# Early loading of the query-projection weights and block inputs, moved from the start of each projection to the end of the previous one

A Trainium2 kernel in Tile, reviewed for correctness before it was run.

## The reference

~~~python
import numpy as np
import jax
import jax.numpy as jnp
def _softmax(x, axis=-1):
    return jax.nn.softmax(x, axis=axis)
def _gelu(x):
    return jax.nn.gelu(x, approximate=True)
def _silu(x):
    return jax.nn.silu(x)
def _sigmoid(x):
    return jax.nn.sigmoid(x)
def _layernorm(x, axis=-1, eps=1e-05):
    m = jnp.mean(x, axis=axis, keepdims=True)
    v = jnp.var(x, axis=axis, keepdims=True)
    return (x - m) / jnp.sqrt(v + eps)
def _scatter_add(tgt, idx, src, axis=0):
    return tgt.at[idx].add(src)
def _segment_sum(src, seg, n):
    return jax.ops.segment_sum(src, seg, n)
kernel_name = 'mk_seq_postln_d1_jaxref_r4_66ff6c'
def setup_inputs(seed: int=0):
    np.random.seed(seed)
    _w = jnp.asarray
    def _L0_attn_setup():
        import jax, jax.numpy as jnp
        import numpy as np
        HID = 512
        H = 16
        QLR = 384
        KVLR = 128
        DN = 128
        DR = 64
        DV = 128
        DQ = DN + DR
        B = 2
        S = 512
        THETA = 10000.0
        EPS = 1e-06
        def rms_norm(x, w, eps=EPS):
            x32 = x.astype(jnp.float32)
            var = jnp.mean(x32 * x32, axis=-1, keepdims=True)
            return (w * (x32 * jax.lax.rsqrt(var + eps))).astype(x.dtype)
        def rotate_half(x):
            x1, x2 = jnp.split(x, 2, axis=-1)
            return jnp.concatenate((-x2, x1), axis=-1)
        def rope_tables(seq_len, dim, base=THETA):
            inv_freq = 1.0 / base ** (jnp.arange(0, dim, 2, dtype=jnp.float32) / dim)
            t = jnp.arange(seq_len, dtype=jnp.float32)
            freqs = jnp.outer(t, inv_freq)
            emb = jnp.concatenate((freqs, freqs), -1)
            return (jnp.cos(emb), jnp.sin(emb))
        key = jax.random.key(seed)
        ks = jax.random.split(key, 8)
        sd = lambda fan_in: 1.0 / np.sqrt(fan_in)
        return {'hidden_states': jax.random.normal(ks[0], (B, S, HID), jnp.float32), 'w_qa': jax.random.normal(ks[1], (QLR, HID), jnp.float32) * sd(HID), 'q_a_ln_w': jnp.ones((QLR,), jnp.float32), 'w_qb': jax.random.normal(ks[2], (H * DQ, QLR), jnp.float32) * sd(QLR), 'w_kva': jax.random.normal(ks[3], (KVLR + DR, HID), jnp.float32) * sd(HID), 'kv_a_ln_w': jnp.ones((KVLR,), jnp.float32), 'w_kvb': jax.random.normal(ks[4], (H * (DN + DV), KVLR), jnp.float32) * sd(KVLR), 'w_o': jax.random.normal(ks[5], (HID, H * DV), jnp.float32) * sd(H * DV)}
    _L0_attn_in = _L0_attn_setup()
    def _L0_ffn_setup():
        import jax, jax.numpy as jnp
        import numpy as np
        key = jax.random.key(seed)
        k1, k2, k3, k4 = jax.random.split(key, 4)
        B, S, D_IN, D_OUT = (4, 1024, 512, 512)
        x = jax.random.normal(k1, (B, S, D_IN), dtype=jnp.float32)
        weight = jax.random.normal(k2, (D_OUT, D_IN), dtype=jnp.float32) * 0.02
        scale_weight = jax.random.uniform(k3, (D_OUT,), dtype=jnp.float32, minval=0.5, maxval=1.5)
        bias = jax.random.normal(k4, (D_OUT,), dtype=jnp.float32) * 0.02
        return {'x': x, 'weight': weight, 'scale_weight': scale_weight, 'bias': bias}
    _L0_ffn_in = _L0_ffn_setup()
    _d = {'L0_attn_hidden_states': _L0_attn_in['hidden_states'], 'L0_attn_w_qa': _L0_attn_in['w_qa'], 'L0_attn_q_a_ln_w': _L0_attn_in['q_a_ln_w'], 'L0_attn_w_qb': _L0_attn_in['w_qb'], 'L0_attn_w_kva': _L0_attn_in['w_kva'], 'L0_attn_kv_a_ln_w': _L0_attn_in['kv_a_ln_w'], 'L0_attn_w_kvb': _L0_attn_in['w_kvb'], 'L0_attn_w_o': _L0_attn_in['w_o'], 'L0_ffn_weight': _L0_ffn_in['weight'], 'L0_ffn_scale_weight': _L0_ffn_in['scale_weight'], 'L0_ffn_bias': _L0_ffn_in['bias']}
    _x0 = _d['L0_attn_hidden_states']
    _d['L0_attn_hidden_states'] = jax.random.normal(jax.random.fold_in(jax.random.key(seed), 1), (1, 2048, 512), dtype=_x0.dtype)
    del _x0
    return _d
def reference(L0_attn_hidden_states, L0_attn_w_qa, L0_attn_q_a_ln_w, L0_attn_w_qb, L0_attn_w_kva, L0_attn_kv_a_ln_w, L0_attn_w_kvb, L0_attn_w_o, L0_ffn_weight, L0_ffn_scale_weight, L0_ffn_bias):
    def _L0_attn_ref(hidden_states, w_qa, q_a_ln_w, w_qb, w_kva, kv_a_ln_w, w_kvb, w_o):
        import jax, jax.numpy as jnp
        import numpy as np
        HID = 512
        H = 16
        QLR = 384
        KVLR = 128
        DN = 128
        DR = 64
        DV = 128
        DQ = DN + DR
        B = 2
        S = 512
        THETA = 10000.0
        EPS = 1e-06
        def rms_norm(x, w, eps=EPS):
            x32 = x.astype(jnp.float32)
            var = jnp.mean(x32 * x32, axis=-1, keepdims=True)
            return (w * (x32 * jax.lax.rsqrt(var + eps))).astype(x.dtype)
        def rotate_half(x):
            x1, x2 = jnp.split(x, 2, axis=-1)
            return jnp.concatenate((-x2, x1), axis=-1)
        def rope_tables(seq_len, dim, base=THETA):
            inv_freq = 1.0 / base ** (jnp.arange(0, dim, 2, dtype=jnp.float32) / dim)
            t = jnp.arange(seq_len, dtype=jnp.float32)
            freqs = jnp.outer(t, inv_freq)
            emb = jnp.concatenate((freqs, freqs), -1)
            return (jnp.cos(emb), jnp.sin(emb))
        b, s, _ = hidden_states.shape
        scale = DQ ** (-0.5)
        cos, sin = rope_tables(s, DR)
        cq = rms_norm(hidden_states @ w_qa.T, q_a_ln_w)
        q = (cq @ w_qb.T).reshape(b, s, H, DQ).transpose(0, 2, 1, 3)
        q_nope, q_pe = (q[..., :DN], q[..., DN:])
        q_pe = q_pe * cos + rotate_half(q_pe) * sin
        ckv = hidden_states @ w_kva.T
        k_pe = ckv[..., KVLR:].reshape(b, s, 1, DR).transpose(0, 2, 1, 3)
        k_pe = k_pe * cos + rotate_half(k_pe) * sin
        ckv_l = rms_norm(ckv[..., :KVLR], kv_a_ln_w)
        kv = (ckv_l @ w_kvb.T).reshape(b, s, H, DN + DV).transpose(0, 2, 1, 3)
        k_nope, v = (kv[..., :DN], kv[..., DN:])
        q_full = jnp.concatenate([q_nope, q_pe], axis=-1)
        k_full = jnp.concatenate([k_nope, jnp.broadcast_to(k_pe, (b, H, s, DR))], axis=-1)
        scores = jnp.einsum('bhqd,bhkd->bhqk', q_full, k_full) * scale
        causal = jnp.triu(jnp.ones((s, s), dtype=bool), k=1)
        scores = jnp.where(causal, -jnp.inf, scores)
        attn = jax.nn.softmax(scores.astype(jnp.float32), axis=-1).astype(q_full.dtype)
        out = jnp.einsum('bhqk,bhkd->bhqd', attn, v)
        out = out.transpose(0, 2, 1, 3).reshape(b, s, H * DV)
        return out @ w_o.T
    def _L0_ffn_ref(x, weight, scale_weight, bias):
        import jax, jax.numpy as jnp
        import numpy as np
        w = weight * scale_weight[:, None]
        out = jnp.einsum('bsi,oi->bso', x, w) + bias
        return out
    x = L0_attn_hidden_states
    x = _layernorm(x + _L0_attn_ref(x, L0_attn_w_qa, L0_attn_q_a_ln_w, L0_attn_w_qb, L0_attn_w_kva, L0_attn_kv_a_ln_w, L0_attn_w_kvb, L0_attn_w_o), axis=-1)
    x = _layernorm(x + _L0_ffn_ref(x, L0_ffn_weight, L0_ffn_scale_weight, L0_ffn_bias), axis=-1)
    return x
_drawn_inputs = setup_inputs
def setup_inputs(seed=0):
    import zlib
    import numpy as np
    out = dict(_drawn_inputs(seed))
    spreads = {'L0_attn_q_a_ln_w': (1.0, 0.6), 'L0_attn_kv_a_ln_w': (1.0, 0.2)}
    factors = {'L0_ffn_bias': 3.389}
    for name, (base, spread) in spreads.items():
        noise = np.random.default_rng([zlib.crc32(name.encode()), seed]).standard_normal(out[name].shape)
        drawn = base * np.exp(spread * noise) if base else spread * noise
        out[name] = jnp.asarray(drawn.astype(out[name].dtype))
    for name, factor in factors.items():
        out[name] = (out[name] * factor).astype(out[name].dtype)
    return out
~~~

## The kernel before

This version passed the check below.

~~~python
import math
from contextlib import ExitStack
import concourse.bass as bass
import concourse.tile as tile
from concourse import mybir
from concourse._compat import with_exitstack
from concourse.masks import make_identity
F16 = mybir.dt.float16
BF16 = mybir.dt.bfloat16
F32 = mybir.dt.float32
F32R = mybir.dt.float32r
AF = mybir.ActivationFunctionType
ALU = mybir.AluOpType
AX = mybir.AxisListType
PSUM = bass.MemoryType.PSUM
DRAM = bass.MemoryType.DRAM
P = 128
S = 2048
HID = 512
H = 16
LT = 3
KT = 4
NB = 4
QB = 512
NPAIR = H // 2
SM_SCALE = 192 ** -0.5
V_UP = 1024.0
P_UP = 16384.0
NEG = -1.0e30
def chunks(nk):
    if nk <= 512:
        return [[(0, max(nk, 256))]]
    if nk <= 1024:
        return [[(0, nk // 2), (nk // 2, nk // 2)]]
    if nk == 1152:
        return [[(0, 384), (384, 384)], [(768, 384)]]
    r = nk - 1024
    if r <= 512:
        return [[(0, 512), (512, 512)], [(1024, r)]]
    return [[(0, 512), (512, 512)], [(1024, r // 2), (1024 + r // 2, r // 2)]]
@with_exitstack
def mla_block(ctx: ExitStack, tc: tile.TileContext, a, out):
    nc = tc.nc
    dram = ctx.enter_context(tc.tile_pool(name="dram", bufs=1, space=DRAM))
    const = ctx.enter_context(tc.tile_pool(name="const", bufs=1))
    small = ctx.enter_context(tc.tile_pool(name="small", bufs=6))
    def move(queue, dst, src):
        queue.dma_start(dst.bitcast(F32), src.bitcast(F32))
    def split(ps, h, l, scale=None):
        if scale is None:
            nc.scalar.activation(h, ps, AF.Copy)
            nc.vector.tensor_tensor(l, ps, h.bitcast(F32), ALU.subtract)
        else:
            nc.scalar.activation(h, ps, AF.Copy, scale=scale)
            nc.vector.scalar_tensor_tensor(l, ps, scale, h.bitcast(F32), ALU.mult, ALU.subtract)
    cq_d = [dram.tile([P, 2, LT, QB], F32R, name=f"cq_d{b}") for b in range(NB)]
    wq_d = [dram.tile([P, 2, LT, 512], F32R, name=f"wq_d{g}") for g in range(4)]
    wpe_d = [dram.tile([P, 2, LT, 256], F32R, name=f"wpe_d{g}") for g in range(4)]
    wvo_d = [dram.tile([P, 2, 2, HID], F32R, name=f"wvo_d{p}") for p in range(NPAIR)]
    pe_d = [dram.tile([2, 2, P, QB], F32R, name=f"pe_d{g}") for g in range(2)]
    ot_d = [[dram.tile([P, 4, 256], F32, name=f"ot_d{b}_{p}") for p in range(NPAIR)] for b in range(NB)]
    ident = const.tile([P, P], F32, name="ident")
    make_identity(nc, ident)
    identb = const.tile([P, P], BF16, name="identb")
    nc.vector.tensor_copy(identb, ident)
    maskb = const.tile([P, P], BF16, name="maskb")
    nc.gpsimd.dma_start(maskb, a["mask"])
    ones = const.tile([P, 1], F32, name="ones")
    nhalf = const.tile([P, 4], F32, name="nhalf")
    nc.vector.memset(nhalf, -0.5)
    nc.scalar.activation(ones, nhalf[:, 0:1], AF.Copy, scale=-2.0)
    qln = const.tile([P, LT], F32, name="qln")
    nc.scalar.dma_start(qln, a["qln"])
    kvln = const.tile([P, 1], F32, name="kvln")
    nc.scalar.dma_start(kvln, a["kvln"])
    kvln_o = const.tile([P, 1], F32, name="kvln_o")
    nc.vector.tensor_scalar_mul(kvln_o, kvln, 1.0 / (V_UP * P_UP))
    rq = const.tile([P, S // P], F32, name="rq")
    ctx_kv = ctx.enter_context(ExitStack())
    kv = ctx_kv.enter_context(tc.tile_pool(name="kv", bufs=1))
    Kn = kv.tile([P, 2, S], F32R, name="Kn")
    Kp = kv.tile([P, 2, S], F32R, name="Kp")
    V = [kv.tile([P, 2, 4, P], F16, name=f"V{b}") for b in range(NB)]
    with tc.tile_pool(name="ps_w", bufs=1, space=PSUM) as ps_w:
        ramp = V[3][:, 0].rearrange("p t d -> p (t d)")
        nc.vector.memset(ramp, 0.0)
        idle = ps_w.tile([P, 512], F32, name="idle")
        for _ in range(10):
            nc.tensor.matmul(idle, ramp[:, :P], ramp, start=True, stop=True)
    blk = ctx.enter_context(tc.tile_pool(name="blk", bufs=2, side="right"))
    ctx_p = ctx.enter_context(ExitStack())
    prj = ctx_p.enter_context(tc.tile_pool(name="prj", bufs=1, side="right"))
    psum = {}
    ctx_a = ctx.enter_context(ExitStack())
    psum["m"] = ctx_a.enter_context(tc.tile_pool(name="ps_m0", bufs=4, space=PSUM, side="right"))
    psum["s"] = ctx_a.enter_context(tc.tile_pool(name="ps_s0", bufs=2, space=PSUM))
    blk0 = ctx_a.enter_context(tc.tile_pool(name="blk0", bufs=2))
    pa = ctx_a.enter_context(tc.tile_pool(name="pa", bufs=1))
    pa2 = ctx_a.enter_context(tc.tile_pool(name="pa2", bufs=2))
    def split_tile(raw, n, name, step):
        h = pa.tile([P, KT, n], F32R, name=f"{name}_h")
        l = pa.tile([P, KT, n], F32R, name=f"{name}_l")
        for i in range(0, KT, step):
            split(raw[:, i : i + step], h[:, i : i + step], l[:, i : i + step])
        return h, l
    def weights_q(g, direct=None):
        if direct is None:
            wk = pa.tile([P, 4, P], F32, tag="wk", name=f"wk{g}")
            nc.scalar.dma_start(wk, a["wk"][:, 4 * g : 4 * g + 4])
        else:
            wk = direct[2]
        for lt in range(LT):
            sc = qln[:, lt : lt + 1]
            if direct is None:
                raw = pa2.tile([P, 256], F32, tag="wraw", name=f"rpe{g}_{lt}", bufs=4)
                nc.scalar.dma_start(raw, a["wpe"][:, lt, g])
            else:
                raw = direct[4][:, lt]
            if direct is None:
                to = pa2.tile([P, 2, 256], F32R, tag="st", name=f"wpst{g}_{lt}")
            else:
                to = direct[1][:, :, lt]
            split(raw, to[:, 0], to[:, 1], sc)
            move(nc.sync, wpe_d[g][:, :, lt], to)
        for lt in range(LT):
            sc = qln[:, lt : lt + 1]
            if direct is None:
                raw = pa2.tile([P, 4, P], F32, tag="wraw", name=f"wqb{g}_{lt}", bufs=4)
                nc.scalar.dma_start(raw, a["wqb"][g, :, lt])
            else:
                raw = direct[3][:, lt]
            ps = psum["m"].tile([P, 512], F32, tag="m", name=f"ps_wq{g}_{lt}")
            for j in range(4):
                nc.tensor.matmul(ps[:, j * P : (j + 1) * P], raw[:, j, :], wk[:, j, :], start=True, stop=True)
            st = pa2.tile([P, 2, 512], F32R, tag="st", name=f"wst{g}_{lt}")
            if direct is None:
                split(ps, st[:, 0], st[:, 1], sc)
                move(nc.sync, wq_d[g][:, :, lt], st)
            else:
                to = direct[0][:, :, lt]
                split(ps[:, :256], to[:, 0], to[:, 1], sc)
                split(ps[:, 256:], st[:, 0, 256:], st[:, 1, 256:], sc)
                move(nc.sync, wq_d[g][:, :, lt, :256], to)
                move(nc.sync, wq_d[g][:, :, lt, 256:], st[:, :, 256:])
            yield
    def weights_o(pool):
        def load(h):
            wv = pool.tile([P, P], F32, tag="wv", name=f"wv{h}")
            state["queue"].dma_start(wv, a["wv"][:, h])
            wo = pool.tile([P, HID], F32, tag="wo", name=f"wo{h}")
            state["queue"].dma_start(wo, a["wo"][:, h])
            return wv, wo
        raw = load(0)
        for h in range(H):
            wv, wo = raw
            if h + 1 < H:
                raw = load(h + 1)
            ps = psum["m"].tile([P, 512], F32, tag="m", name=f"ps_wo{h}")
            nc.tensor.matmul(ps, wv, wo, start=True, stop=True)
            st = pool.tile([P, 2, HID], F32R, tag="st", name=f"wost{h}", bufs=1)
            split(ps, st[:, 0], st[:, 1], kvln_o)
            put_off(wvo_d[h // 2][:, :, h % 2].bitcast(F32), st.bitcast(F32))
            yield
    def rsqrt(dst, ms, n, eps):
        t = small.tile([P, 4], F32, tag="rs", name="rs_t")
        nc.gpsimd.tensor_scalar_add(t[:, :n], ms, eps)
        nc.gpsimd.tensor_tensor(dst, t[:, :n], nhalf[:, :n], ALU.pow)
    def project_x(hb, wkv, wqa, direct=None, raws=None):
        b, o = hb // 2, (hb % 2) * 256
        half = slice(o, o + 256)
        xh = pa2.tile([P, KT, 256], F32R, tag="xh", name=f"xh{hb}")
        xl = pa2.tile([P, KT, 256], F32R, tag="xl", name=f"xl{hb}")
        for kt in range(0, KT, 2):
            if raws is None:
                xr = pa2.tile([P, 2, 256], F32, tag="wraw", name=f"xr{hb}_{kt}", bufs=4)
                nc.scalar.dma_start(xr, a["xT"][hb, :, kt : kt + 2])
            else:
                xr = raws[:, kt : kt + 2]
            split(xr, xh[:, kt : kt + 2], xl[:, kt : kt + 2])
        csk = pa.tile([P, 2, 2, 64], F32, tag="csk", name=f"csk{hb}")
        nc.scalar.dma_start(csk, a["csk"][hb])
        yield
        flip = []
        for i in range(2):
            ps = psum["m"].tile([P, 512], F32, tag="m", name=f"ps_kv{hb}_{i}")
            cols = slice(i * P, (i + 1) * P)
            n = 0
            for kt in range(KT):
                for x_, w_ in ((xh, wkv[0]), (xh, wkv[1]), (xl, wkv[0])):
                    nc.tensor.matmul(ps[:, :256], x_[:, kt, cols], w_[:, kt, :], start=n == 0, stop=n == 11)
                    n += 1
            junk = pa2.tile([P, P], F32, tag="junk", name="junk")
            ms = small.tile([P, 1], F32, tag="ms", name="ms")
            nc.scalar.activation(junk, ps[:, :P], AF.Square, scale=P ** -0.5, accum_out=ms)
            rot = pa2.tile([P, 2, 64], F32, tag="rot", name="rot")
            nc.vector.tensor_tensor(
                rot, ps[:, P:256].rearrange("p (a d) -> p a d", a=2), csk[:, i], ALU.mult
            )
            rk = small.tile([P, 2], F32, tag="rk", name="rk")
            rsqrt(rk[:, 0:1], ms, 1, 1e-6)
            nk = pa2.tile([P, P], F32, tag="nk", name="nk")
            nc.vector.tensor_scalar(nk, ps[:, :P], rk[:, 0:1], None, ALU.mult)
            kp = pa2.tile([P, 2, 64], F32, tag="kp", name="kp")
            for d in range(2):
                nc.gpsimd.tensor_tensor(kp[:, d, :], rot[:, 0, :], rot[:, 1, :], ALU.add)
            t = 2 * (hb % 2) + i
            vh, vl = V[b][:, 0, t, :], V[b][:, 1, t, :]
            nc.scalar.activation(vh, nk, AF.Copy, scale=V_UP)
            nc.vector.scalar_tensor_tensor(vl, nk, V_UP, vh, ALU.mult, ALU.subtract)
            flip.append((nk, kp))
            if i:
                query_norms()
            yield
        acc = pa2.tile([P, 256], F32, tag="acc", name=f"acc{hb}")
        for lt in range(LT):
            ps = psum["m"].tile([P, 512], F32, tag="m", name=f"ps_cq{hb}_{lt}")
            n = 0
            for kt in range(KT):
                for w_, x_ in ((wqa[0], xh), (wqa[0], xl), (wqa[1], xh)):
                    nc.tensor.matmul(
                        ps[:, :256], w_[:, kt, lt * P : (lt + 1) * P], x_[:, kt, :], start=n == 0, stop=n == 11
                    )
                    n += 1
            if direct is None:
                st = pa2.tile([P, 2, 256], F32R, tag="st", name=f"cqst{hb}_{lt}")
                split(ps[:, :256], st[:, 0], st[:, 1])
                move(nc.sync, cq_d[b][:, :, lt, half], st)
            else:
                split(ps[:, :256], direct[:, 0, lt, half], direct[:, 1, lt, half])
            sq = pa2.tile([P, 256], F32, tag="sq", bufs=1, name=f"sq{hb}_{lt}") if lt else acc
            nc.scalar.activation(sq, ps[:, :256], AF.Square, scale=(LT * P) ** -0.5)
            if lt:
                nc.vector.tensor_tensor(acc, acc, sq, ALU.add)
            if lt == 1:
                pt = psum["m"].tile([P, 2, 2, P], F32, tag="m", name=f"ps_kt{hb}")
                for i, (nk, kp) in enumerate(flip):
                    nc.tensor.transpose(pt[:, 0, i, :], nk, ident)
                    nc.tensor.transpose(pt[:, 1, i, :], kp.rearrange("p a d -> p (a d)"), ident)
                cols = slice(hb * 256, (hb + 1) * 256)
                for k_, K in ((0, Kn), (1, Kp)):
                    split(pt[:, k_].rearrange("p a c -> p (a c)"), K[:, 0, cols], K[:, 1, cols])
            yield
        norms.append((hb, acc))
    norms = []
    def query_norms():
        while norms:
            hb, acc = norms.pop()
            ps = psum["m"].tile([P, 512], F32, tag="m", name=f"ps_rq{hb}")
            for t in range(2):
                nc.tensor.matmul(ps[:, t : t + 1], acc[:, t * P : (t + 1) * P], ones, start=True, stop=True)
            msq = small.tile([P, 2], F32, tag="msq", name="msq")
            nc.vector.tensor_copy(msq, ps[:, :2])
            rc = rq[:, 2 * hb : 2 * hb + 2]
            rsqrt(rc, msq, 2, 1e-6)
            nc.gpsimd.tensor_scalar_mul(rc, rc, SM_SCALE)
    state = {"queue": nc.gpsimd}
    later = []
    def put_off(dst, src, n=0):
        if state["queue"] is nc.gpsimd:
            nc.gpsimd.dma_start(dst, src)
        else:
            later.append([n, dst, src])
    def put_in(all=False):
        kept = []
        for n, dst, src in later:
            if n == 0 or all:
                nc.sync.dma_start(dst, src)
            else:
                kept.append([n - 1, dst, src])
        later[:] = kept
    def load_block(b):
        cq = prj.tile([P, 2, LT, QB], F32R, tag="cq", name=f"cq{b}")
        if b:
            move(state["queue"], cq, cq_d[b])
        cs = prj.tile([P, 2, QB], F32, tag="cs", name=f"cs{b}")
        (state["queue"] if b else nc.sync).dma_start(cs, a["csq"][b])
        state["cq"], state["cs"] = cq, cs
    def project_pe(b, g, direct=None):
        w = prj.tile([P, 2, LT, 256], F32R, tag="wpe", name=f"wpe{b}_{g}") if direct is None else direct
        if direct is None:
            move(state["queue"], w, wpe_d[g])
        cq, cs = state["cq"], state["cs"]
        prod = prj.tile([P, 2, 2, QB], F32, tag="prod", name=f"prod{b}_{g}")
        for x in range(2):
            ps = psum["m"].tile([P, QB], F32, tag="m", name=f"ps_pe{b}_{g}_{x}")
            n = 0
            for lt in range(LT):
                for i, k in ((0, 0), (0, 1), (1, 0)):
                    nc.tensor.matmul(
                        ps, w[:, i, lt, x * P : (x + 1) * P], cq[:, k, lt, :], start=n == 0, stop=n == 8
                    )
                    n += 1
            for k in range(2):
                nc.vector.tensor_tensor(prod[:, k, x, :], ps, cs[:, k ^ x, :], ALU.mult)
            yield
        rp, tp = prod[:, 0], prod[:, 1]
        eng = nc.vector if (b, g) == (0, 0) else nc.gpsimd
        eng.tensor_tensor(rp[:, 0, :], rp[:, 0, :], rp[:, 1, :], ALU.subtract)
        eng.tensor_tensor(rp[:, 1, :], tp[:, 0, :], tp[:, 1, :], ALU.add)
        ph = prj.tile([P, 2, QB], F32R, tag="ph", name=f"ph{b}_{g}")
        pl = tp.bitcast(F32R)
        nc.scalar.activation(ph, rp, AF.Copy)
        if b:
            nc.vector.tensor_tensor(pl, rp, ph.bitcast(F32), ALU.subtract)
        pe = blk.tile([P, 4, QB], F32R, tag="pe", name=f"pe{b}_{g}")
        if b == 0 or (b, g) == (1, 0):
            for j in range(4):
                q = slice(32 * j, 32 * j + 32)
                for x in range(2):
                    nc.scalar.activation(pe[32 * x : 32 * x + 32, j, :], rp[q, x, :], AF.Copy)
                    (nc.gpsimd if (b, g) == (0, 0) and j % 2 else nc.vector).tensor_tensor(
                        pe[64 + 32 * x : 96 + 32 * x, j, :], rp[q, x, :], ph[q, x, :].bitcast(F32), ALU.subtract
                    )
        else:
            for i, src in enumerate((ph, pl)):
                put_off(pe_d[g % 2][i].rearrange("x p n -> p x n").bitcast(F32), src.bitcast(F32))
            for i in range(2):
                for x in range(2):
                    r0 = 64 * i + 32 * x
                    put_off(
                        pe[r0 : r0 + 32].bitcast(F32),
                        pe_d[g % 2][i, x].rearrange("(j r) n -> r j n", j=4).bitcast(F32),
                        1,
                    )
        state["pe", b, g] = pe
    def project_nope(b, p, direct=None):
        w = prj.tile([P, 2, LT, 256], F32R, tag="wq", name=f"wq{b}_{p}") if direct is None else direct
        c0 = (p % 2) * 256
        if direct is None:
            move(state["queue"], w, wq_d[p // 2][:, :, :, c0 : c0 + 256])
        cq = state["cq"]
        qn = blk.tile([P, 2, 2, QB], F32R, tag="qn", name=f"qn{b}_{p}")
        for j in range(2):
            ps = psum["m"].tile([P, QB], F32, tag="m", name=f"ps_qn{b}_{p}_{j}")
            n = 0
            for lt in range(LT):
                for i, k in ((0, 0), (0, 1), (1, 0)):
                    nc.tensor.matmul(
                        ps, w[:, i, lt, j * P : (j + 1) * P], cq[:, k, lt, :], start=n == 0, stop=n == 8
                    )
                    n += 1
            split(ps, qn[:, 0, j, :], qn[:, 1, j, :], kvln)
            if j == 1:
                state["qn", b, p] = qn
            yield
    def project(b, p):
        if p == 0:
            load_block(b)
        if p % 2 == 0:
            yield from project_pe(b, p // 2)
        yield from project_nope(b, p)
    def score(ps, c0, w, b, p, j, qt, masked):
        qs = slice(qt * P, (qt + 1) * P)
        qn = state["qn", b, p]
        pe = state["pe", b, p // 2]
        qh, ql = qn[:, 0, j, qs], qn[:, 1, j, qs]
        qp = pe[:, 2 * (p % 2) + j, qs]
        by_product = b == 0 or b == 3 and j == 0
        ops = [(qh, Kn, 0), (qh, Kn, 1), (ql, Kn, 0), (qp, Kp, 0), (qp, Kp, 1)]
        n = 0
        for lhs, K, i in ops:
            nc.tensor.matmul(ps[:, :w], lhs, K[:, i, c0 : c0 + w], start=n == 0, stop=n == 4)
            if n == 1 and masked is not None and by_product:
                nc.tensor.matmul(ps[:, masked : masked + P], identb, maskb, start=False, stop=False)
            n += 1
        if masked is not None and not by_product:
            dg = ps[:, masked : masked + P]
            nc.vector.tensor_tensor(dg, dg, maskb, ALU.add)
    def head_scores(pool, b, p, j, qt, nk, prev):
        t = 4 * b + qt
        r = rq[:, t : t + 1]
        cks = chunks(nk)
        nt = len(cks)
        neg = small.tile([P, 2], F32, tag="neg", name="neg")
        tiles = []
        for ti, ck in enumerate(cks):
            if b == 2 and ti == 1:
                ps = psum["t"].tile([P, 1, 512], F32, tag="t", name=f"s{b}_{p}_{qt}_{j}_{ti}", bufs=2)
            else:
                ps = psum["s"].tile(
                    [P, 2, 512], F32, tag="s", name=f"s{b}_{p}_{qt}_{j}_{ti}", bufs=2 if b == 2 else 3
                )
            w = ck[0][1]
            for ci, (c0, w) in enumerate(ck):
                d = nk - P - c0
                score(ps[:, ci, :], c0, w, b, p, j, qt, d if 0 <= d < w else None)
            v = ps[:, : len(ck), :w]
            if ti == nt - 1 == 0:
                next(prev, None)
            nc.vector.tensor_reduce(neg[:, ti : ti + 1], v, axis=AX.XY, op=ALU.max, negate=True)
            tiles.append((v, ck[0][0], len(ck), w))
            if ti < nt - 1:
                next(prev, None)
                next(prev, None)
        bias = small.tile([P, 1], F32, tag="bias", name="bias")
        if nt == 1:
            nc.vector.tensor_scalar(bias, neg[:, 0:1], r, None, ALU.mult)
        else:
            nc.vector.tensor_scalar(bias, neg[:, 0:1], neg[:, 1:2], r, ALU.min, ALU.mult)
        for _ in prev:
            pass
        pr = pool.tile([P, nk], F32, tag="pr", name=f"pr{b}_{p}_{qt}_{j}")
        sums = small.tile([P, 2], F32, tag="sums", name="sums")
        for ti, (v, c0, n, w) in enumerate(tiles):
            nc.scalar.activation(
                pr[:, c0 : c0 + n * w].rearrange("p (a c) -> p a c", a=n),
                v,
                AF.Exp,
                bias=bias,
                scale=r,
                accum_out=sums[:, ti : ti + 1],
            )
        inv = small.tile([P, 1], F32, tag="inv", name="inv")
        if nt == 1:
            nc.vector.tensor_scalar(inv, sums[:, 0:1], 1.0 / P_UP, None, ALU.mult)
        else:
            nc.vector.tensor_scalar(inv, sums[:, 0:1], sums[:, 1:2], 1.0 / P_UP, ALU.add, ALU.mult)
        nc.vector.reciprocal(inv, inv)
        return pr, inv
    def head_probs(pool, b, p, j, qt, nk, PT, pr, inv):
        hl = pool.tile([P, 2, nk], F16, tag="hl", name=f"hl{b}_{p}_{qt}_{j}")
        step = nk if nk <= 1024 else nk // 2
        cuts = [slice(c, c + step) for c in range(0, nk, step)]
        for c in cuts:
            nc.scalar.activation(hl[:, 0, c], pr[:, c], AF.Copy, scale=inv)
        yield
        for c in cuts:
            nc.vector.scalar_tensor_tensor(hl[:, 1, c], pr[:, c], inv, hl[:, 0, c], ALU.mult, ALU.subtract)
            if c != cuts[-1]:
                yield
        n2 = 2 * nk
        nc.sync.dma_start_transpose(
            PT[:, j * n2 : (j + 1) * n2].rearrange("p (k q) -> p k q", q=P), hl.rearrange("p a c -> p (a c)")
        )
        put_in()
    def pair_scores(pool, b, p, qt, nk):
        t = 4 * b + qt
        r = rq[:, t : t + 1]
        w = max(nk, 256)
        ps = psum["s"].tile([P, 2, 512], F32, tag="s", name=f"s{b}_{p}_{qt}")
        for j in range(2):
            score(ps[:, j, :], 0, w, b, p, j, qt, nk - P)
        neg = small.tile([P, 2], F32, tag="neg", name="neg")
        nc.vector.tensor_reduce(neg, ps[:, :, :nk], axis=AX.X, op=ALU.max, negate=True)
        bias = small.tile([P, 2], F32, tag="bias", name="bias")
        nc.vector.tensor_scalar(bias, neg, r, None, ALU.mult)
        pr = pool.tile([P, 2, nk], F32, tag="pr", name=f"pr{b}_{p}_{qt}")
        sums = small.tile([P, 2], F32, tag="sums", name="sums")
        for j in range(2):
            nc.scalar.activation(
                pr[:, j, :], ps[:, j, :nk], AF.Exp, bias=bias[:, j : j + 1], scale=r, accum_out=sums[:, j : j + 1]
            )
        inv = small.tile([P, 2], F32, tag="inv", name="inv")
        nc.vector.tensor_scalar(inv, sums, 1.0 / P_UP, None, ALU.mult)
        nc.vector.reciprocal(inv, inv)
        return pr, inv
    def pair_probs(pool, b, p, qt, nk, PT, pr, inv):
        hl = pool.tile([P, 2, 2, nk], F16, tag="hl", name=f"hl{b}_{p}_{qt}")
        for j in range(2):
            iv = inv[:, j : j + 1]
            nc.scalar.activation(hl[:, j, 0, :], pr[:, j, :], AF.Copy, scale=iv)
            nc.vector.scalar_tensor_tensor(hl[:, j, 1, :], pr[:, j, :], iv, hl[:, j, 0, :], ALU.mult, ALU.subtract)
        nc.sync.dma_start_transpose(
            PT[:, : 4 * nk].rearrange("p (k q) -> p k q", q=P), hl.rearrange("p j a c -> p (j a c)")
        )
        yield
    def values(b, p, qt, nk, PT):
        kts = nk // P
        v = PT[:, : 4 * nk].rearrange("p (j a k q) -> p j a k q", j=2, a=2, k=kts)
        ps = psum["m"].tile([P, 512], F32, tag="m", name=f"o{b}_{p}_{qt}")
        n = 0
        for k in range(kts):
            if k == kts // 2:
                yield
            vt = V[k // 4]
            for i, l in ((0, 0), (0, 1), (1, 0)):
                nc.tensor.matmul(
                    ps[:, :256], vt[:, i, k % 4, :], v[:, :, l, k, :], start=n == 0, stop=n == 3 * kts - 1
                )
                n += 1
        ot = blk.tile([P, 256], F32, tag="ot", name=f"ot{b}_{p}_{qt}")
        nc.scalar.activation(ot, ps[:, :256], AF.Copy)
        put_off(ot_d[b][p][:, qt, :], ot)
        yield
    fillers = []
    def fill(n=1):
        while n > 0 and fillers:
            try:
                next(fillers[0])
                n -= 1
            except StopIteration:
                fillers.pop(0)
    def drain():
        while fillers:
            fill()
    wkv_r = blk.tile([P, KT, 256], F32, tag="pe", name="wkv_r")
    wqa_r = blk.tile([P, KT, LT * P], F32, tag="pe", name="wqa_r")
    x_r = [blk.tile([P, KT, 256], F32, tag="qn", name=f"x_r{hb}") for hb in range(2)]
    wqb_r = prj.tile([P, LT, 4, P], F32, tag="prod", name="wqb_r")
    wpe_r = prj.tile([P, LT, 256], F32, tag="ph", name="wpe_r")
    wk0 = pa.tile([P, 4, P], F32, tag="wk", name="wk0")
    for kt in range(0, KT, 2):
        nc.sync.dma_start(x_r[0][:, kt : kt + 2], a["xT"][0, :, kt : kt + 2])
        nc.sync.dma_start(wkv_r[:, kt : kt + 2], a["wkv"][:, kt : kt + 2])
    for kt in range(0, KT, 2):
        nc.sync.dma_start(wqa_r[:, kt : kt + 2], a["wqa"][:, kt : kt + 2])
    nc.sync.dma_start(x_r[1], a["xT"][1])
    nc.sync.dma_start(wk0, a["wk"][:, 0:4])
    nc.sync.dma_start(wqb_r, a["wqb"][0])
    nc.sync.dma_start(wpe_r, a["wpe"][:, :, 0])
    load_block(0)
    wpe0 = prj.tile([P, 2, LT, 256], F32R, tag="wpe", name="wpe0_0")
    wq0 = prj.tile([P, 2, LT, 256], F32R, tag="wq", name="wq0_0")
    wkv = split_tile(wkv_r, 256, "wkv", 2)
    wqa = split_tile(wqa_r, LT * P, "wqa", 1)
    for hb in range(2):
        for _ in project_x(hb, wkv, wqa, state["cq"], x_r[hb]):
            pass
    for _ in weights_q(0, (wq0, wpe0, wk0, wqb_r, wpe_r)):
        pass
    query_norms()
    for _ in project_nope(0, 0, wq0):
        pass
    for _ in project_pe(0, 0, wpe0):
        pass
    for _ in weights_q(1):
        pass
    def rest_of_x():
        for i in range(2, 8):
            yield from project_x(i, wkv, wqa)
        query_norms()
    def rest_of_w():
        for g in range(2, 4):
            yield from weights_q(g)
    side = [rest_of_x(), rest_of_w()]
    probs, vals = [], []
    def flush():
        while probs:
            for _ in probs.pop():
                pass
    def units(pool, ring, b):
        lag = min(ring.shape[1] // (2048 * (b + 1)) - 1, 3)
        for p in range(NPAIR):
            put_in(True)
            if p + 1 < NPAIR:
                fillers.append(project(b, p + 1))
            elif b + 1 < NB:
                fillers.append(project(b + 1, 0))
            if b == NB - 1 and p == NPAIR - 1:
                ctx_p.close()
                state["pcr"] = ctx.enter_context(tc.tile_pool(name="pcr", bufs=2, side="right", reuse_waits="tile"))
            for qt in range(4):
                nk = (4 * b + qt + 1) * P
                if (b, p, qt) == (0, NPAIR - 1, 3):
                    s0, PT = -4 * nk, prj.tile([P, 4 * nk], F16, tag="prod", name="carry")
                else:
                    s0 = room(2048 * (b + 1), ring.shape[1])
                    PT = ring[:, s0 : s0 + 4 * nk]
                vg = values(b, p, qt, nk, PT)
                if nk <= 512:
                    pi = pair_scores(pool, b, p, qt, nk)
                    flush()
                    probs.append(pair_probs(pool, b, p, qt, nk, PT, *pi))
                    fill()
                    next(side[0], None)
                    if p and qt % 2:
                        next(side[1], None)
                    if qt % 2:
                        next(side[0], None)
                    run_values(lag)
                    run_values(lag)
                else:
                    for j in range(2):
                        prev = probs.pop() if probs else iter(())
                        pi = head_scores(pool, b, p, j, qt, nk, prev)
                        probs.append(head_probs(pool, b, p, j, qt, nk, PT, *pi))
                        if b == 2 and j == 0 and qt % 2:
                            next(side[0])
                        early = b == 1 and p + 1 < NPAIR
                        if j != early or qt == 0 and (early or b == 2 and p > 0):
                            fill()
                        run_values(lag)
                vals.append([vg, 0, s0, s0 + 4 * nk])
            drain()
    def half_values():
        next(vals[0][0])
        vals[0][1] += 1
        if vals[0][1] == 2:
            vals.pop(0)
    def run_values(depth):
        for _ in range(1 + len(vals) - depth):
            half_values()
    def room(n, size):
        while True:
            for c in range(0, size - n + 1, n):
                if all(c + n <= v[2] or c >= v[3] for v in vals):
                    return c
            if len(vals) == 1:
                flush()
            half_values()
    def finish():
        flush()
        while vals:
            half_values()
    ring0 = pa.tile([P, 3 * 2048], F16, name="ring0")
    units(blk0, ring0, 0)
    for g in side:
        for _ in g:
            pass
    flush()
    while len(vals) > 1:
        half_values()
    ctx_a.close()
    ctx_m = ctx.enter_context(ExitStack())
    psum["m"] = ctx_m.enter_context(tc.tile_pool(name="ps_m", bufs=2, space=PSUM, side="right", reuse_waits="tile"))
    blk13 = ctx_m.enter_context(tc.tile_pool(name="blk13", bufs=2, reuse_waits="tile"))
    ring = blk13.tile([P, 12 * 2048], F16, name="ring", bufs=1)
    side[:] = [weights_o(blk13)]
    state["queue"] = nc.sync
    with tc.manual_schedule(engines={mybir.EngineType.PE, mybir.EngineType.SP}):
        for b in range(1, NB):
            with ExitStack() as ctx_s:
                for k in ("t", "s") if b == 2 else "s":
                    psum[k] = ctx_s.enter_context(
                        tc.tile_pool(name=f"ps_{k}{b}", bufs=1, space=PSUM, reuse_waits="tile")
                    )
                units(blk13, ring, b)
        put_in(True)
    state["queue"] = nc.gpsimd
    pcr = state["pcr"]
    wvo = [pcr.tile([P, 2, 2, HID], F32R, name=f"wvo{p}", bufs=1) for p in range(2)]
    for p in range(2):
        move(nc.gpsimd, wvo[p], wvo_d[p])
    ps_a = ctx.enter_context(tc.tile_pool(name="ps_a", bufs=4, space=PSUM, reuse_waits="tile"))
    finish()
    ctx_m.close()
    ctx_kv.close()
    ps_f = ctx.enter_context(tc.tile_pool(name="ps_f", bufs=2, space=PSUM, reuse_waits="tile"))
    pc = ctx.enter_context(tc.tile_pool(name="pc", bufs=1, reuse_waits="tile"))
    wvo += [pc.tile([P, 2, 2, HID], F32R, name=f"wvo{p}") for p in range(2, 6)]
    for p in range(2, 6):
        move(nc.gpsimd, wvo[p], wvo_d[p])
    fsc = pc.tile([P, HID], F32, name="fsc")
    nc.gpsimd.dma_start(fsc, a["fsc"].partition_broadcast(P))
    fb = pc.tile([P, HID], F32, name="fb")
    nc.gpsimd.dma_start(fb, a["fb"].partition_broadcast(P))
    fw = pc.tile([P, 2, KT, HID], F32R, name="fw")
    ohl = [[pc.tile([P, 4, 256], F32R, name=f"ohl{p}_{i}") for i in range(2)] for p in range(4)]
    wvo += [pc.tile([P, 2, 2, HID], F32R, name=f"wvo{p}") for p in range(6, NPAIR)]
    for p in range(6, NPAIR):
        move(nc.gpsimd, wvo[p], wvo_d[p])
    def load_fw(kt):
        raw = pc.tile([P, HID], F32, tag="xb", name=f"fraw{kt}", bufs=2)
        nc.scalar.dma_start(raw, a["fw"][:, kt])
        nc.vector.tensor_tensor(raw, raw, fsc, ALU.mult)
        split(raw, fw[:, 0, kt, :], fw[:, 1, kt, :])
    def layer_norm(dst, src):
        st = small.tile([P, 6], F32, tag="bn", name="bn")
        nc.vector.bn_stats(st, src)
        mv = small.tile([P, 2], F32, tag="mv", name="mv")
        nc.vector.bn_aggr(mv, st)
        r = small.tile([P, 1], F32, tag="lnr", name="lnr")
        rsqrt(r, mv[:, 1:2], 1, 1e-5)
        nc.vector.tensor_scalar(dst, src, mv[:, 0:1], r, ALU.subtract, ALU.mult)
    def latent(b, p, last):
        o = pcr.tile([P, 4, 256], F32, tag="o", name=f"o{b}_{p}")
        nc.sync.dma_start(o, ot_d[b][p])
        if last and p >= 4:
            oh, ol = ohl[p - 4]
        else:
            oh = pcr.tile([P, 4, 256], F32R, tag="oh", name=f"oh{b}_{p}")
            ol = pcr.tile([P, 4, 256], F32R, tag="ol", name=f"ol{b}_{p}")
        split(o, oh, ol)
        return oh, ol
    def accumulate(acc, p, t, oh, ol):
        for j in range(2):
            c = slice(j * P, (j + 1) * P)
            for n, (l, i) in enumerate(((oh, 0), (oh, 1), (ol, 0))):
                nc.tensor.matmul(
                    acc,
                    l[:, t, c],
                    wvo[p][:, i, j, :],
                    start=p == 0 and j == 0 and n == 0,
                    stop=p == NPAIR - 1 and j == 1 and n == 2,
                )
    def residual(b, t, acc):
        x = pc.tile([P, HID], F32, tag="x", name=f"x{b}_{t}", bufs=4)
        nc.sync.dma_start(x, a["x"][4 * b + t])
        nc.vector.tensor_tensor(x, acc, x, ALU.add)
        return x
    def first_norm(b, t, x):
        x1 = pc.tile([P, HID], F32, tag="x1", name=f"x1_{b}_{t}", bufs=4)
        layer_norm(x1, x)
        return x1
    def ffn(t, x1):
        pt = ps_f.tile([P, KT, P], F32, tag="tp", name=f"tp{t}")
        for kt in range(KT):
            nc.tensor.transpose(pt[:, kt, :], x1[:, kt * P : (kt + 1) * P], ident)
        xt = pc.tile([P, 2, KT, P], F32R, tag="xt", name=f"xt{t}", bufs=2)
        split(pt, xt[:, 0], xt[:, 1])
        xb = pc.tile([P, HID], F32, tag="xb", name=f"xb{t}", bufs=2)
        nc.gpsimd.tensor_tensor(xb, x1, fb, ALU.add)
        yield 1
        ps = ps_f.tile([P, HID], F32, tag="ff", name=f"ff{t}")
        n = 0
        for kt in range(KT):
            for l, i in ((0, 0), (0, 1), (1, 0)):
                nc.tensor.matmul(ps, xt[:, l, kt, :], fw[:, i, kt, :], start=n == 0, stop=n == 11)
                n += 1
        nc.vector.tensor_tensor(xb, ps, xb, ALU.add)
        layer_norm(xb, xb)
        nc.sync.dma_start(out[0, t * P : (t + 1) * P, :], xb)
    late = []
    def advance(n=1):
        for _ in range(n):
            if late and next(late[0], None) is None:
                late.pop(0)
    ET = mybir.EngineType
    CUT = 2
    with tc.manual_schedule(engines={ET.PE}):
        order = [(b, p) for b in range(NB) for p in range(NPAIR)]
        cuts = {order[0]: latent(0, 0, False)}
        for b in range(NB):
            last = b == NB - 1
            accs = [ps_a.tile([P, HID], F32, tag="acc", name=f"acc{b}_{t}") for t in range(4)]
            for p in range(CUT if last else NPAIR):
                nxt = order[NPAIR * b + p + 1]
                cuts[nxt] = latent(*nxt, nxt[0] == NB - 1)
                for t in range(4):
                    accumulate(accs[t], p, t, *cuts[b, p])
                    if (p, t) in ((1, 2), (2, 0), (2, 2), (3, 0), (3, 2), (4, 0), (4, 2), (5, 0)):
                        advance()
                if b == 0 and p >= 4:
                    load_fw(p - 4)
            if last:
                for p in range(CUT + 1, NPAIR):
                    cuts[b, p] = latent(b, p, True)
            if not last:
                xs = [residual(b, t, accs[t]) for t in range(4)]
                late += [ffn(4 * b + t, first_norm(b, t, xs[t])) for t in range(4)]
                continue
            for t in range(4):
                for i, p in enumerate(range(CUT, NPAIR)):
                    accumulate(accs[t], p, t, *cuts[b, p])
                    advance(((2, 0, 0, 1, 1, 0), (1, 1, 0, 1, 1, 0), (1, 0, 1, 0, 1, 0), (0, 0, 0, 0, 1, 0))[t][i])
                late.append(ffn(4 * b + t, first_norm(b, t, residual(b, t, accs[t]))))
        while late:
            advance()
def _layout(i):
    import numpy as np
    x = np.asarray(i["L0_attn_hidden_states"])[0]
    wqa = np.asarray(i["L0_attn_w_qa"])
    wqb = np.asarray(i["L0_attn_w_qb"]).reshape(H, 192, LT * P)
    wkva = np.asarray(i["L0_attn_w_kva"])
    wkvb = np.asarray(i["L0_attn_w_kvb"]).reshape(H, 256, P)
    wo = np.asarray(i["L0_attn_w_o"])
    d = {}
    d["x"] = x.reshape(S // P, P, HID)
    d["xT"] = x.T.reshape(KT, P, 2 * NB, 256).transpose(2, 1, 0, 3)
    pe = wkva[P:]
    w = np.concatenate([wkva[:P], pe, pe[32:], pe[:32]], 0)
    d["wkv"] = w.T.reshape(KT, P, 256).transpose(1, 0, 2)
    d["wqa"] = wqa.T.reshape(KT, P, LT * P).transpose(1, 0, 2)
    d["qln"] = np.asarray(i["L0_attn_q_a_ln_w"]).reshape(LT, P).T
    d["kvln"] = np.asarray(i["L0_attn_kv_a_ln_w"]).reshape(P, 1)
    d["wqb"] = wqb[:, :P].reshape(4, 4, P, LT, P).transpose(0, 2, 3, 1, 4)
    wpe = wqb[:, P:].reshape(4, 4, 2, 32, LT, P)
    d["wpe"] = wpe.transpose(5, 4, 0, 2, 1, 3).reshape(P, LT, 4, 256)
    d["wk"] = wkvb[:, :P].transpose(1, 0, 2)
    d["wv"] = wkvb[:, P:].transpose(1, 0, 2)
    d["wo"] = wo.T.reshape(H, P, HID).transpose(1, 0, 2)
    d["fw"] = np.asarray(i["L0_ffn_weight"]).T.reshape(KT, P, HID).transpose(1, 0, 2)
    d["fsc"] = np.asarray(i["L0_ffn_scale_weight"])
    d["fb"] = np.asarray(i["L0_ffn_bias"])
    f32 = np.float32
    power = (10000.0 ** (np.arange(0, 64, 2) / 64)).astype(f32)
    freqs = np.outer(np.arange(S, dtype=f32), f32(1) / power).astype(f32)
    cos = np.cos(freqs.astype(np.float64)).astype(f32)
    sin = np.sin(freqs.astype(np.float64)).astype(f32)
    csq = np.stack([np.tile(cos.T, (4, 1)), np.tile(sin.T, (4, 1))], 1)
    d["csq"] = csq.reshape(P, 2, NB, QB).transpose(2, 0, 1, 3)
    csk = np.stack([np.concatenate([cos, cos], 1), np.concatenate([-sin, sin], 1)], 1)
    d["csk"] = csk.reshape(2 * NB, 2, P, 2, 64).transpose(0, 2, 1, 3, 4)
    d["mask"] = np.triu(np.full((P, P), NEG, f32), 1)
    return {k: np.ascontiguousarray(v) for k, v in d.items()}
def kernel(**inputs):
    import concourse.bacc as bacc
    from concourse.bass_utils import run_bass_kernel_spmd
    arrays = _layout(inputs)
    nc = bacc.Bacc("TRN2", target_bir_lowering=False, num_devices=1)
    args = {
        k: nc.dram_tensor(f"in_{k}_dram", v.shape, mybir.dt.from_np(v.dtype), kind="ExternalInput").ap()
        for k, v in arrays.items()
    }
    out = nc.dram_tensor("out_0_dram", (1, S, HID), F32, kind="ExternalOutput").ap()
    with tile.TileContext(nc, schedule_with_timeline_sim=True) as tc:
        mla_block(tc, args, out)
    r = run_bass_kernel_spmd(nc, [{f"in_{k}_dram": v for k, v in arrays.items()}], core_ids=[0])
    return r.results[0]["out_0_dram"]
~~~

## The change

The projection steps used to allocate and load their weight slices when they began, so the first matmuls waited for a DMA. The change issues the load for the next step as soon as the current step has traced its last matmul on the single `wq` or `wpe` slot, and hands the tile over through `state`. `load_block(b + 1)` likewise moves to the end of the last nope projection of block `b`. The DMA then overlaps with softmax and value work, with no additional SBUF.

~~~diff
--- before.py
+++ after.py
@@ -268,18 +268,29 @@
             else:
                 kept.append([n - 1, dst, src])
         later[:] = kept
     def load_block(b):
+        if b == NB:
+            return
         cq = prj.tile([P, 2, LT, QB], F32R, tag="cq", name=f"cq{b}")
         if b:
             move(state["queue"], cq, cq_d[b])
         cs = prj.tile([P, 2, QB], F32, tag="cs", name=f"cs{b}")
         (state["queue"] if b else nc.sync).dma_start(cs, a["csq"][b])
         state["cq"], state["cs"] = cq, cs
+    def load_wq(b, p):
+        if b == NB:
+            return
+        w = state["wq", b, p] = prj.tile([P, 2, LT, 256], F32R, tag="wq", name=f"wq{b}_{p}")
+        c0 = (p % 2) * 256
+        move(state["queue"], w, wq_d[p // 2][:, :, :, c0 : c0 + 256])
+    def load_wpe(b, g):
+        if b == NB:
+            return
+        w = state["wpe", b, g] = prj.tile([P, 2, LT, 256], F32R, tag="wpe", name=f"wpe{b}_{g}")
+        move(state["queue"], w, wpe_d[g])
     def project_pe(b, g, direct=None):
-        w = prj.tile([P, 2, LT, 256], F32R, tag="wpe", name=f"wpe{b}_{g}") if direct is None else direct
-        if direct is None:
-            move(state["queue"], w, wpe_d[g])
+        w = state.pop(("wpe", b, g)) if direct is None else direct
         cq, cs = state["cq"], state["cs"]
         prod = prj.tile([P, 2, 2, QB], F32, tag="prod", name=f"prod{b}_{g}")
         for x in range(2):
             ps = psum["m"].tile([P, QB], F32, tag="m", name=f"ps_pe{b}_{g}_{x}")
@@ -291,8 +302,10 @@
                     )
                     n += 1
             for k in range(2):
                 nc.vector.tensor_tensor(prod[:, k, x, :], ps, cs[:, k ^ x, :], ALU.mult)
+            if x:
+                load_wpe(*((b, g + 1) if g < 3 else (b + 1, 0)))
             yield
         rp, tp = prod[:, 0], prod[:, 1]
         eng = nc.vector if (b, g) == (0, 0) else nc.gpsimd
         eng.tensor_tensor(rp[:, 0, :], rp[:, 0, :], rp[:, 1, :], ALU.subtract)
@@ -323,12 +336,9 @@
                         1,
                     )
         state["pe", b, g] = pe
     def project_nope(b, p, direct=None):
-        w = prj.tile([P, 2, LT, 256], F32R, tag="wq", name=f"wq{b}_{p}") if direct is None else direct
-        c0 = (p % 2) * 256
-        if direct is None:
-            move(state["queue"], w, wq_d[p // 2][:, :, :, c0 : c0 + 256])
+        w = state.pop(("wq", b, p)) if direct is None else direct
         cq = state["cq"]
         qn = blk.tile([P, 2, 2, QB], F32R, tag="qn", name=f"qn{b}_{p}")
         for j in range(2):
             ps = psum["m"].tile([P, QB], F32, tag="m", name=f"ps_qn{b}_{p}_{j}")
@@ -341,12 +351,13 @@
                     n += 1
             split(ps, qn[:, 0, j, :], qn[:, 1, j, :], kvln)
             if j == 1:
                 state["qn", b, p] = qn
+                load_wq(*((b, p + 1) if p + 1 < NPAIR else (b + 1, 0)))
+                if p == NPAIR - 1:
+                    load_block(b + 1)
             yield
     def project(b, p):
-        if p == 0:
-            load_block(b)
         if p % 2 == 0:
             yield from project_pe(b, p // 2)
         yield from project_nope(b, p)
     def score(ps, c0, w, b, p, j, qt, masked):
~~~

## The check

The check is the build for the chip, then a run in the instruction-level simulator with its race detector on. The run must end, and the outputs must be finite and agree with the reference within bounds. The ways it can end:

A. it passes
B. a data race: two accesses to the same memory (SBUF, PSUM or DRAM) that nothing orders, a PSUM bank conflict among them
C. a semaphore race: a wait that different increments can meet, or an increment or clear that is not ordered with a wait and can change what the wait sees
D. deadlock or hang: instructions wait on each other for ever, whether the build finds the cycle, the simulator stops, or the run times out
E. NaN or inf turns up in an output or on the way
F. wrong values: finite, but they differ from the reference by more than the check allows
G. a read of memory that was never written or still holds another tile's data, or an access out of bounds
H. the build refuses the kernel: no space, an operand or instruction that the hardware rules do not allow, or a check of the builder such as low-precision accumulation
I. the chip stops the program with an error

## The review, before the run

**DRAM sources of the early loads (highest risk).** `wpe_d[g]` and `wq_d[g]` are filled by `weights_q(g)`. Tile derives dependencies from trace order, so a load traced before its producer gets no read-after-write edge. The later write only gains a write-after-read edge. Each load must therefore be traced after its `weights_q`.

The prologue order is unchanged: `weights_q(0, ...)`, `query_norms()`, `project_nope(0, 0, wq0)`, `project_pe(0, 0, wpe0)`, then `weights_q(1)`.

- `project_nope(0, 0)` at `j == 1` calls `load_wq(0, 1)`, which reads columns 256..511 of `wq_d[0]`. `weights_q(0)` has already written them, so this is safe.
- `project_pe(0, 0)` at `x == 1` calls `load_wpe(0, 1)`. It runs `move(state["queue"], w, wpe_d[1])`, but the only writer of `wpe_d[1]` is `move(nc.sync, wpe_d[g][:, :, lt], to)` inside `weights_q(1)`, the next loop in the prologue. All of `wpe_d[1]` is read before any of it is written.

In the old code that load was traced inside `project(0, 2)`, a filler at `p = 1`, well after `weights_q(1)`.

Two more early loads have the same problem in `units(blk0, ring0, 0)`. There each `qt` runs `fill()` first, and `next(side[1], None)` only afterwards, when `p and qt % 2`.

- At `p=1, qt=1`, `fill()` reaches `x == 1` of `project_pe(0, 1)` and traces `load_wpe(0, 2)`. The first step of `weights_q(2)` comes a few lines later in the same trip, so `wpe_d[2]` is unwritten.
- At `p=2, qt=1`, `fill()` reaches `j == 1` of `project_nope(0, 3)` and traces `load_wq(0, 4)`. `weights_q(2)` has done lt 0 and 1, but lt 2 comes after the fill. One third of that slice of `wq_d[2]` is unwritten.

The later ones are safe.
- `weights_q(3)` starts at `p=2, qt=3`, before `load_wpe(0, 3)` at `p=3, qt=1`.
- It ends at `p=3, qt=3`, before `load_wq(0, 6)` at `p=4, qt=1`.
- `load_wq(0, 2)` follows the complete `weights_q(1)`.

**Block inputs.** `load_block(1)` is traced at `p=6, qt=1`. `side[0]` takes six steps per pair and `project_x` has six yields, so `project_x(2)` and `project_x(3)` finish in the first two pairs. `cq_d[1]` is complete. Later blocks read complete data.

**Slot reuse.** `wq`, `wpe`, `cq` and `cs` have one slot each. Every new load is traced after the last matmul reading the old tile. `cs` is last read by `project_pe(b, 3)`, before `load_block(b + 1)`. Release waits cover this, so no overwrite is in flight.

**Keys and ends.** Each `state.pop` has exactly one earlier load. `b == NB` returns early in all three loaders, so nothing new is allocated from `prj` around `ctx_p.close()`.

**Manual schedule.** From `b = 1`, loads sit on SP in trace order and wait for PE matmuls traced earlier. Edges all point backwards, so no cycle appears.

**Shapes, dtypes, numerics.** Slices, bitcasts and matmul order are unchanged. The PSUM pools are untouched.

**How it shows.** `wpe_d[1]` has no earlier write and, under Tile, no slot at the time of the read. The first symptom should be a refused read of never-written memory. If the copy is allowed, the NaN fill goes through `wpe0_1` into the rotary queries and the scores. Ordinary finite errors need non-NaN scratch.

Least trusted place: `load_wpe(*((b, g + 1) if g < 3 else (b + 1, 0)))` when called from the prologue with `b = g = 0`.

A 3%, B 3%, C 1%, D 6%, E 19%, F 3%, G 60%, H 4%, I 1%.

Forecast: G.

## The result

The version produced NaN or inf.

~~~text
NonfiniteError: wpe_d1_72 has 196608 nan elements, 100%
~~~

## The repair

A later version passed the same check. Against the failing version:

~~~diff
--- before.py
+++ after.py
@@ -289,6 +289,8 @@
         w = state["wpe", b, g] = prj.tile([P, 2, LT, 256], F32R, tag="wpe", name=f"wpe{b}_{g}")
         move(state["queue"], w, wpe_d[g])
     def project_pe(b, g, direct=None):
+        if direct is None and ("wpe", b, g) not in state:
+            load_wpe(b, g)
         w = state.pop(("wpe", b, g)) if direct is None else direct
         cq, cs = state["cq"], state["cs"]
         prod = prj.tile([P, 2, 2, QB], F32, tag="prod", name=f"prod{b}_{g}")
@@ -304,7 +306,8 @@
             for k in range(2):
                 nc.vector.tensor_tensor(prod[:, k, x, :], ps, cs[:, k ^ x, :], ALU.mult)
             if x:
-                load_wpe(*((b, g + 1) if g < 3 else (b + 1, 0)))
+                if b or g == 3:
+                    load_wpe(*((b, g + 1) if g < 3 else (b + 1, 0)))
             yield
         rp, tp = prod[:, 0], prod[:, 1]
         eng = nc.vector if (b, g) == (0, 0) else nc.gpsimd
@@ -337,6 +340,8 @@
                     )
         state["pe", b, g] = pe
     def project_nope(b, p, direct=None):
+        if direct is None and ("wq", b, p) not in state:
+            load_wq(b, p)
         w = state.pop(("wq", b, p)) if direct is None else direct
         cq = state["cq"]
         qn = blk.tile([P, 2, 2, QB], F32R, tag="qn", name=f"qn{b}_{p}")
@@ -352,7 +357,8 @@
             split(ps, qn[:, 0, j, :], qn[:, 1, j, :], kvln)
             if j == 1:
                 state["qn", b, p] = qn
-                load_wq(*((b, p + 1) if p + 1 < NPAIR else (b + 1, 0)))
+                if b or p == NPAIR - 1:
+                    load_wq(*((b, p + 1) if p + 1 < NPAIR else (b + 1, 0)))
                 if p == NPAIR - 1:
                     load_block(b + 1)
             yield
~~~

## Which parts matter

Each of these was run through the same check:

- only the part of the repair at lines 292 to 292 (from `w = state.pop(("wpe", b, g)) if direct is None else direct`) of the failing version: produced NaN or inf, as before
- only the part of the repair at lines 340 to 340 (from `w = state.pop(("wq", b, p)) if direct is None else direct`) of the failing version: produced NaN or inf, as before
- the repair without its part at lines 307 to 307 (from `load_wpe(*((b, g + 1) if g < 3 else (b + 1, 0)))`) of the failing version: produced NaN or inf, as before
- the repair without its part at lines 355 to 355 (from `load_wq(*((b, p + 1) if p + 1 < NPAIR else (b + 1, 0)))`) of the failing version: produced NaN or inf ("NonfiniteError: wq_d2_69 has 65536 nan elements, 33.33333333333333%")

## Why

The fault is that two loads were moved ahead of the code that fills their DRAM source. The lines are `load_wpe(*((b, g + 1) if g < 3 else (b + 1, 0)))` at `x == 1` of `project_pe`, and `load_wq(*((b, p + 1) if p + 1 < NPAIR else (b + 1, 0)))` at `j == 1` of `project_nope`. The dependency tracker orders accesses in the order the code issues them. A read issued before its writer is not made to wait for that write; at most the write waits for the read.

**The message.** In the prologue, `project_pe(0, 0, wpe0)` runs before `weights_q(1)`. At `x == 1` it calls `load_wpe(0, 1)`, which copies all of `wpe_d[1]`. The only writer of that tile is `move(nc.sync, wpe_d[g][:, :, lt], to)` inside `weights_q(1)`, issued later. The tile is `[P, 2, LT, 256]`, which is 128 · 2 · 3 · 256 = 196608 elements. The message counts 196608 NaN, 100%, so not one element had been written when it was read.

**The second line fails by itself.** With the `wpe` load guarded and the `wq` load not, the run reports `wq_d2_69` with 65536 NaN, 33.3%.

- The first `next` on `weights_q(2)` does all of `wpe_d[2]` and lt 0 of `wq_d[2]`. The second does lt 1 and the third does lt 2.
- In `units`, these steps come at `p=1, qt=1`, then `p=1, qt=3`, then `p=2, qt=1`, each after that trip's `fill()`.
- At `p=2` the filler is `project(0, 3)`. It has no rotary part, so the `fill()` at `qt=1` reaches `j == 1` and calls `load_wq(0, 4)`.
- lt 0 and lt 1 are written by then and lt 2 is not. The missing part of the slice is 128 · 2 · 256 = 65536 of 196608 elements, exactly one third.

By the same count, `load_wpe(0, 2)` at `p=1, qt=1` precedes the first step of `weights_q(2)`. No run shows this one alone; the `wpe_d1` failure comes before it.

**What the repair does.** The guards `if b or g == 3:` and `if b or p == NPAIR - 1:` remove the fault. During block 0 they keep only the loads for block 1, whose sources `wpe_d[0]` and `wq_d[0]` were written in the prologue. From block 1 on, all weight slices exist, so the early loads stay. Both guards are needed: leaving out either one gives NaN.

The two fallbacks, `if direct is None and ("wpe", b, g) not in state:` and its `wq` twin, do not help alone. With the early load still there, the key is already in `state`. They are what the guards require: without them the `state.pop` for block 0 would find no key (not run). They issue each block-0 load at its own projection, as the passing version did, after the `weights_q` step that fills the source.

This is a cure, not a silencing, because each read is now issued after its write and gets a real dependency. Moving `load_block(b + 1)` and adding the `b == NB` returns have nothing to do with the fault. The repair leaves them as they were and passes.

**Not settled.** The message names the buffer but not the instruction that was checked. Whether a fix that moves `weights_q(1)` earlier and keeps some block-0 prefetch would pass is not run.

## On a chip

By the code, yes: nothing orders the early copy after the writes, so block 0 would use whatever bytes the DRAM scratch held as rotary weights for pairs 2 and 3, giving wrong scores that need not be NaN. The Trainium skill, "DMA: Bandwidth & Descriptors", names the earlier DMA's completion semaphore as the ordering a kernel author has between DMAs, and a read issued before its writer does not wait on that writer's semaphore. No chip run is shown.

## The review in hindsight

The review named the cause and chose another letter. It found the exact load, `load_wpe(0, 1)` from the prologue, with its only writer in the later `weights_q(1)`. It also predicted the partial read of `wq_d[2]`, down to the missing third that a later run confirmed.

The step that went wrong is in the last part: "The first symptom should be a refused read of never-written memory." It leaned on "under Tile, no slot at the time of the read", which the review stated without support for a DRAM tile whose first access is a read. The result shows that the buffer `wpe_d1_72` existed and was read as NaN.

In the simulator, never-written memory is filled with NaN, and the message reports NaN in the source buffer. Nothing had written the DRAM tile `wpe_d[1]` when `load_wpe(0, 1)` read it, so the copy met that fill. The review's own next sentence, on the NaN fill, came closer, although the message names the source buffer itself and not the queries or scores. That should have put E ahead of G.

## What to carry to other kernels

When a load is hoisted to an earlier point, find the writer of its source and compare the two places in issue order, including generators advanced step by step and the prologue. A dependency tracker that follows issue order does not make a read wait for a write that comes later; it can make that write wait for the read. Count which parts of the source exist at the hoisted point: here `wpe_d[1]` and `wpe_d[2]` were wholly unwritten and `wq_d[2]` lacked one third. A fallback that loads only when the key is missing does not help while the early load still runs.
